# A change to a kernel

A Trainium2 kernel in raw Bass. Each change is traced through the code before it is run; then its result is given, and at the end why.

## The inputs

The reference program's inputs, by name, type and shape:

~~~text
L0_attn_hidden_states: float32 [2, 512, 512]
L0_attn_w_qa: float32 [512, 192]
L0_attn_g_qa: float32 [192]
L0_attn_w_qb: float32 [192, 6144]
L0_attn_w_kva: float32 [512, 128]
L0_attn_g_kva: float32 [64]
L0_attn_w_kvb: float32 [64, 8192]
L0_attn_w_o: float32 [4096, 512]
L0_ffn_lora_A: float32 [8, 16, 512]
L0_ffn_lora_B: float32 [8, 512, 16]
L0_ffn_W: float32 [512, 512]
L0_ffn_bias: float32 [512]
L0_ffn_lora_weights: float32 [8]
L0_c: float32 [2, 512]
L0_wmod: float32 [512, 3072]
~~~

## The kernel

This version passes the check below. Parts that the changes do not touch are left out, as marked.

~~~python
from contextlib import ExitStack
import numpy as np
import concourse.bass as bass
from concourse import mybir
B, S, H = 2, 512, 512
NH = 32
QR, KVR, RD, ND, VD = 192, 64, 64, 128, 128
P = 128
QT = S // P
TT = B * QT
HC = H // P
QRB = QR - P
PAIRS = NH // 2
UNITS = 2 * B
TILES = UNITS * QT
LP = QR + KVR + RD
LW = LP + QRB
WQ_COLS = 2 * P + KVR
WO_COLS = P + H
SCALING = (ND + RD) ** -0.5
EPS_LN, EPS_RMS = 1e-5, 1e-6
SHIFT_A, SCALE_A, GATE_A, SHIFT_B, SCALE_B, GATE_B = range(6)
LEAD_LOAD_WQ = 36
LEAD_ABSORB = 29
LEAD_SPLIT = 29
LEAD_Q = 24
LEAD_Q_RAW = 23
LEAD_Q_COS = 22
LEAD_ROPE = 22
LEAD_Q_HI = 21
LEAD_Q_LO = 20
LEAD_S = 18
LEAD_EXP = 17
LEAD_NORM = 16
LEAD_T = 15
LEAD_LOW = 14
LEAD_LOAD_WO = 13
LEAD_PV = 11
LEAD_X = 10
LEAD_X_HI = 9
LEAD_X_LO = 8
LEAD_VO = 1
OUT_SLOTS = (5, 6, 7, 9, 10, 11, 13, 14)
LORA_SLOTS = (5, 7, 9, 11)
RAMP = 3
def build(nc, x, w_lat, g_lat_q, g_lat_k, wq_pack, rope_pack, wo_pack, lora_a, lora_b, lora_w,
          w_ffn_t, bias, c_t, w_mod, ident_in, rope_q, rope_k, out):
    fp32 = mybir.dt.float32
    f32r = mybir.dt.float32r
    ALU = mybir.AluOpType
    ACT = mybir.ActivationFunctionType
    AX_X = mybir.AxisListType.X
    x_v = x.rearrange("b (t p) d -> p b t d", p=P)
    out_v = out.rearrange("b (t p) d -> p (b t) d", p=P)
    w_mod_v = w_mod.rearrange("(c p) (s n) -> s p c n", p=P, s=6)
    ctx = ExitStack()
    with ctx:
        def sb(name, shape, dt=fp32, where=ctx):
            return where.enter_context(nc.sbuf_tensor(name, shape, dt))
        def sem(name):
            return ctx.enter_context(nc.semaphore(name))
# ... lines 62 to 69 left out
        gates = sb("gates", [P, 2, B, H])
# ... lines 71 to 83 left out
        qb_lo = sb("qb_lo", [P, B, S], f32r)
        first = ExitStack()
        w_l = sb("w_l", [P, HC, LP], where=first)
        tok = sb("tok", [P, TT, LW], where=first)
        kp = sb("kp", [P, TT, P], where=first)
        c_col = sb("c_col", [P, HC, B], where=first)
        e_col = sb("e_col", [P, HC, B], where=first)
        spare = 3 * QT * S - (HC * LP + TT * LW + TT * P + 2 * HC * B)
        sb("spare", [P, spare], where=first)
        wm = sb("wm", [P, 4, HC, H], where=first)
        first.close()
        pt_hi = sb("pt_hi", [P, 2, QT, S], f32r)
        pt_lo = sb("pt_lo", [P, 2, QT, S], f32r)
        x_low = sb("x_low", [P, B, S])
        x_f = sb("x_f", [P, B, S])
        x_hi = sb("x_hi", [P, B, S], f32r)
        x_lo = sb("x_lo", [P, B, S], f32r)
        m_hi = sb("m_hi", [P, H], f32r)
        m_lo = sb("m_lo", [P, H], f32r)
        wo_in = sb("wo_in", [P, 2, WO_COLS])
# ... lines 104 to 114 left out
        s_bc = sb("s_bc", [P, HC, B, P])
# ... lines 116 to 119 left out
        gate_abs = sb("gate_abs", [P, 2, B, H])
# ... lines 121 to 128 left out
        ps = [ctx.enter_context(nc.psum_tensor(f"ps{i}", [P, S], fp32)) for i in range(8)]
        s_bank, t_bank = ps[0:2], ps[2:4]
        pv_bank = ps[4:6]
        out_bank = ps[6]
# ... lines 133 to 135 left out
        ld_mod = [sem(f"ld_mod{i}") for i in range(6)]
# ... lines 137 to 141 left out
        mod_used = [sem(f"mod_used{i}") for i in range(2)]
        mod2_done = sem("mod2_done")
# ... lines 144 to 146 left out
        gate_done, gate_copied, att_gates_ready, ffn_gates_ready, lora_b_ready, lora_done, w_eff_ready = (
            sem(n) for n in ("gate_done", "gate_copied", "att_gates_ready", "ffn_gates_ready", "lora_b_ready", "lora_done", "w_eff_ready"))
# ... lines 149 to 159 left out
        t_done, t_hi_ready, t_lo_ready, pv_done, x_low_ready, x_ready, x_hi_ready, x_lo_ready = (
            sem(n) for n in ("t_done", "t_hi_ready", "t_lo_ready", "pv_done", "x_low_ready", "x_ready", "x_hi_ready",
                             "x_lo_ready"))
        vo_done, m_hi_ready, m_lo_ready, o_done, o_added = (
            sem(n) for n in ("vo_done", "m_hi_ready", "m_lo_ready", "o_done", "o_added"))
        block = ctx.enter_context(nc.Block())
        def item(it, slot, lead, per_step=TILES):
            ahead, local = divmod(slot + lead, per_step)
            step = it + ahead
            if isinstance(step, int) and not 0 <= step < PAIRS:
                return None
            return step, local
        def is_first(at):
            return isinstance(at[0], int) and at[0] == 0
        def wait_count(eng, semaphore, count):
            if not isinstance(count, int) or count > 0:
                eng.wait_ge(semaphore, count)
        def run_steps(eng, step):
            for it in range(-RAMP, 0):
                step(it)
            with eng.Fori(0, PAIRS - RAMP) as it:
                step(it)
            for it in range(PAIRS - RAMP, PAIRS):
                step(it)
        def finish_gate(engine, link, kind):
            gate, mag = (t[:, kind, :, :].rearrange("p b n -> p (b n)") for t in (gates, gate_abs))
            engine.tensor_scalar(mag, mag, 0.25, None, ALU.max)
            link(engine.tensor_scalar(gate, gate, 0.0, None, ALU.is_ge))
            link(engine.tensor_scalar(gate, gate, 2.0, -1.0, ALU.mult, ALU.add))
            return engine.tensor_tensor(gate, gate, mag, ALU.mult)
        def last_out_bank(tt):
            return (ps[6], ps[0])[tt % 2]
        def turn_banks(tt):
            return (ps[1:3], ps[4:6])[tt % 2]
        def ffn_bank(tt):
            return (ps[3], ps[7])[tt % 2]
        def gate_bank(i):
            return (ps[4], ps[5], ps[6], ps[4])[i]
        def unit_of(tile):
            return tile // QT, tile % QT
        def head_batch(u):
            return divmod(u, B)
        def half(hl):
            return slice(hl * KVR, (hl + 1) * KVR)
        def on_scalar(tile):
            return tile % QT == QT - 1
        def normed_by(tile, g):
            before = sum(on_scalar(k) == on_scalar(tile) for k in range(tile + 1))
            each = TILES // QT if on_scalar(tile) else TILES - TILES // QT
            return (normed_act if on_scalar(tile) else normed), each * g + before
        @block.sync
        def _(sp):
            def load_wq(g):
                sp.dma_start(wq_in[:, :, :], wq_pack[g]).then_inc(ld_wq, 16)
                for ab in range(2):
                    sp.dma_start(w_f[:, :, ab, KVR:P], rope_pack[g][:, :, ab]).then_inc(ld_wq, 16)
            sp.dma_start(c_col[:, :, :], c_t.rearrange("(c p) b -> p c b", p=P)).then_inc(ld_c, 16)
            sp.dma_start(ident[:, :], ident_in).then_inc(ld_ident, 16)
            sp.dma_start(xs[:, 0:QT, :], x_v[:, 0]).then_inc(ld_x[0], 16)
            sp.dma_start(wm[:, 0], w_mod_v[SCALE_A]).then_inc(ld_mod[SCALE_A], 16)
            sp.dma_start(wm[:, 1], w_mod_v[SHIFT_A]).then_inc(ld_mod[SHIFT_A], 16)
            sp.dma_start(w_l[:, :, :], w_lat.rearrange("(c p) n -> p c n", p=P)).then_inc(ld_wl, 16)
            sp.dma_start(xs[:, QT:TT, :], x_v[:, 1]).then_inc(ld_x[1], 16)
            load_wq(0)
            sp.dma_start(ropek[:, :, :, :], rope_k).then_inc(ld_small, 16)
            sp.dma_start(ropeq[:, :, :], rope_q).then_inc(ld_small, 16)
            sp.dma_start(gq[:, :], g_lat_q).then_inc(ld_small, 16)
            sp.dma_start(gk[:, :], g_lat_k.partition_broadcast(P)).then_inc(ld_small, 16)
            sp.dma_start(bias_b[:, :], bias.partition_broadcast(P)).then_inc(ld_small, 16)
            sp.dma_start(wm[:, 3], w_mod_v[GATE_A]).then_inc(ld_mod[GATE_A], 16)
            sp.wait_ge(mod_used[0], 1)
            sp.dma_start(wm[:, 0], w_mod_v[SHIFT_B]).then_inc(ld_mod[SHIFT_B], 16)
            sp.wait_ge(mod_used[1], 1)
            sp.dma_start(wm[:, 1], w_mod_v[GATE_B]).then_inc(ld_mod[GATE_B], 16)
            sp.dma_start(wm[:, 2], w_mod_v[SCALE_B]).then_inc(ld_mod[SCALE_B], 16)
            sp.dma_start(lora_a_sb[:, :], lora_a).then_inc(ld_lora, 16)
            sp.dma_start(lora_b_sb[:, :], lora_b).then_inc(ld_lora, 16)
            sp.dma_start(lora_w_sb[:, :], lora_w).then_inc(ld_lora, 16)
            sp.dma_start(w_eff[:, :, :], w_ffn_t.rearrange("(c p) n -> p c n", p=P)).then_inc(ld_lora, 16)
            def step(it):
                for slot in range(TILES):
                    at = item(it, slot, LEAD_LOAD_WQ)
                    if at and at[1] == 0 and not is_first(at):
                        g, _ = at
                        wait_count(sp, wl_ready, 2 * g)
                        wait_count(sp, wb_ready, 2 * g)
                        load_wq(g)
                    at = item(it, slot, LEAD_LOAD_WO)
                    if at and at[1] == 0:
                        g, _ = at
                        wait_count(sp, vo_done, g)
                        if is_first(at):
                            sp.wait_ge(gate_done, B)
                        sp.dma_start(wo_in[:, :, :], wo_pack[g]).then_inc(ld_wo, 16)
                    at = item(it, slot, LEAD_Q_RAW)
                    if at and at[1] % QT == 0:
                        g, tile = at
                        n = UNITS * g + tile // QT
                        sp.wait_ge(q_raw_ready, n + 1)
                        sp.dma_start(q_rot[64:96, :], q_raw[96:128, :]).then_inc(rot_moved, 16)
                        sp.dma_start(q_rot[96:128, :], q_raw[64:96, :]).then_inc(rot_moved, 16)
            sp.wait_ge(rot_clear, 1)
            run_steps(sp, step)
            for tt in range(TT):
                sp.wait_ge(y_ready, tt + 1)
                sp.dma_start(out_v[:, tt, :], acc[:, tt, :]).then_inc(stored, 16)
            sp.wait_ge(stored, 16 * TT)
        @block.tensor
        def _(pe):
            mm = nc.tensor.matmul
            def turn_x(b, ready, count, done, banks):
                pe.wait_ge(ready, count)
                for c in range(HC):
                    for t in range(QT):
                        last = nc.tensor.transpose(banks[c][:, t * P:(t + 1) * P],
                                                   acc[:, QT * b + t, c * P:(c + 1) * P], ident[:, :])
                    last.then_inc(done, 1)
            def mod_columns(bank, place, buf, section, done, chunks=range(HC)):
                pe.wait_ge(ld_mod[section], 16)
                for n in chunks:
                    col = (place * HC + n) * B
                    for k in range(HC):
                        last = mm(bank[:, col:col + B], wm[:, buf, k, n * P:(n + 1) * P], s_col[:, k, :],
                                  start=(k == 0), stop=(k == HC - 1))
                last.then_inc(done, 1)
            def absorb():
                for hl in range(2):
                    for ab in range(2):
                        col = (2 * hl + ab) * KVR
                        last = mm(q_bank[:, col:col + KVR], wq_in[:, hl, ab * P:(ab + 1) * P],
                                  wq_in[:, hl, 2 * P:WQ_COLS], start=True, stop=True)
                last.then_inc(absorbed, 1)
            def turn_latents(b):
                pe.wait_ge(kq_ready, b + 1)
                for j in range(3):
                    for t in range(QT):
                        tt = QT * b + t
                        src = kp[:, tt, :] if j == 0 else tok[:, tt, (j - 1) * P:j * P]
                        last = nc.tensor.transpose(ps[j][:, t * P:(t + 1) * P], src, ident[:, :])
                    last.then_inc(kq_turned, 1)
# ... lines 300 to 324 left out
            def project(it, m, bank):
                b, t = divmod(m, QT)
                if m == 0:
                    pe.wait_ge(m_lo_ready, it + 1)
                if t == 0:
                    pe.wait_ge(x_hi_ready, B * it + b + 1)
                    pe.wait_ge(x_lo_ready, B * it + b + 1)
                cols = slice(t * P, (t + 1) * P)
                mm(bank[:, :], x_lo[:, b, cols], m_hi[:, :], start=True, stop=False)
                mm(bank[:, :], x_hi[:, b, cols], m_lo[:, :], start=False, stop=False)
                mm(bank[:, :], x_hi[:, b, cols], m_hi[:, :], start=False, stop=True).then_inc(o_done, 1)
            def ramp_work(it, slot):
                if it == -2 and slot == 11:
                    turn_latents(1)
                if it == -2 and slot == 12:
                    pe.wait_ge(kqt_lo, 6)
                    pe.wait_ge(kc_ready, B)
                if it == -2 and slot >= TILES // 2:
                    i, k0 = (slot - TILES // 2) // 2, slot % 2 * (HC // 2)
                    kind, b = divmod(i, B)
                    if k0 == 0:
                        pe.wait_ge(ld_mod[(GATE_A, GATE_B)[kind]], 16)
                        pe.wait_ge(silu_bc, 1)
                        if i == 3:
                            pe.wait_ge(gate_copied, 2)
                    for k in range(k0, k0 + HC // 2):
                        last = mm(gate_bank(i)[:, :], s_bc[:, k, b, :], wm[:, (3, 1)[kind], k, :],
                                  start=(k == 0), stop=(k == HC - 1))
                    if k0:
                        last.then_inc(gate_done, 1)
                if it == -1 and slot < 4:
                    place, odd = divmod(slot, 2)
                    if slot == 0:
                        pe.wait_ge(gate_copied, 2 * 2 * B)
                    mod_columns(out_bank, place, (2, 0)[place], (SCALE_B, SHIFT_B)[place], mod2_done,
                                range(2 * odd, 2 * odd + 2))
                if it == -1 and slot in LORA_SLOTS:
                    c = LORA_SLOTS.index(slot)
                    if c == 0:
                        pe.wait_ge(lora_b_ready, 1)
                        pe.wait_ge(modc_ready, 2)
                    else:
                        pe.wait_ge(w_eff_ready, c)
                    mm(out_bank[:, :], lora_a_sb[:, c * P:(c + 1) * P], lora_b_sb[:, :],
                       start=True, stop=True).then_inc(lora_done, 1)
            def step(it):
                for slot in range(TILES):
# ... lines 372 to 385 left out
                    if at:
# ... lines 387 to 389 left out
                        if t == 0:
                            pe.wait_ge(q_hi_ready, UNITS * g + u + 1)
                            pe.wait_ge(q_lo_ready, UNITS * g + u + 1)
                        wait_count(pe, exp_done, n - 1)
                        bank, cols, b = s_bank[tile % 2], slice(t * P, (t + 1) * P), head_batch(u)[1]
# ... lines 395 to 399 left out
                    if at and at[1] == 0 and not is_first(at):
                        g, _ = at
                        pe.wait_ge(ld_wq, 48 * (g + 1))
                        wait_count(pe, q_cos_ready, UNITS * (g - 1) + UNITS - 1)
                        absorb()
                    at = item(it, slot, LEAD_Q)
                    if at and at[1] % QT == 0:
# ... lines 407 to 413 left out
                        if u == UNITS - 1:
                            pe.wait_ge(w_copied, min(g + 2, PAIRS) if isinstance(g, int) else g + 2)
                        else:
                            wait_count(pe, q_cos_ready, n)
# ... lines 418 to 424 left out
                    if at:
# ... lines 426 to 437 left out
                        if t == QT - 1:
                            last.then_inc(pv_done, 1)
                    if slot in OUT_SLOTS and item(it, slot, 0) and not (isinstance(it, int) and it == PAIRS - 1):
                        m = OUT_SLOTS.index(slot)
                        if m:
                            pe.wait_ge(o_added, TT + TT * it + m)
                        project(it, m, out_bank)
                    for hl in range(2):
                        at = item(it, slot, LEAD_VO - 2 * hl)
                        if at and at[1] == 0:
                            g, _ = at
                            if hl == 0:
                                pe.wait_ge(ld_wo, 16 * (g + 1))
                                pe.wait_ge(o_added, TT + TT * g)
                            last = mm(out_bank[:, :], wo_in[:, hl, 0:P], wo_in[:, hl, P:WO_COLS],
                                      start=(hl == 0), stop=(hl == 1))
                            if hl == 1:
                                last.then_inc(vo_done, 1)
            run_steps(pe, step)
            for k in range(TT + 4):
                if k < TT:
                    if k >= 2:
                        pe.wait_ge(o_added, TT + TT * (PAIRS - 1) + k - 1)
                    project(PAIRS - 1, k, last_out_bank(k))
                if 0 <= k - 3 < TT:
                    tt = k - 3
                    pe.wait_ge(xn2_ready, tt + 1)
                    if tt >= 2:
                        pe.wait_ge(ht2_first, HC // 2 * (tt - 1))
                        pe.wait_ge(ht2_second, HC // 2 * (tt - 1))
                    for c in range(HC):
                        last = nc.tensor.transpose(turn_banks(tt)[c // 2][:, c % 2 * P:(c % 2 + 1) * P],
                                                   acc[:, tt, c * P:(c + 1) * P], ident[:, :])
                        if c % 2:
                            last.then_inc(xt2_done, 1)
                if 0 <= k - 4 < TT:
                    tt = k - 4
                    b, t = divmod(tt, QT)
                    pe.wait_ge(ht2_first, HC // 2 * (tt + 1))
                    pe.wait_ge(ht2_second, HC // 2 * (tt + 1))
                    if tt == 0:
                        pe.wait_ge(w_eff_ready, HC)
                    if tt >= 2:
                        pe.wait_ge(y_gated, tt - 1)
                    for c in range(HC):
                        last = mm(ffn_bank(tt)[:, :], h_t[:, b, c, t * P:(t + 1) * P], w_eff[:, c, :],
                                  start=(c == 0), stop=(c == HC - 1))
                    last.then_inc(ffn_done, 1)
        @block.vector
        def _(dve):
            v = nc.vector
            chain = [0]
            def link(ins):
                chain[0] += 1
                ins.then_inc(ve, 1)
                dve.wait_ge(ve, chain[0])
            def layer_norm(b, var_done, sd_done, xn_done):
# ... lines 495 to 505 left out
                for tt in tiles:
                    v.tensor_scalar(acc[:, tt, :], xs[:, tt, :], mv[:, tt, 0:1], rs[:, tt:tt + 1],
                                    ALU.subtract, ALU.mult).then_inc(xn_done, 1)
            def modulate(b, c, bank, turned, count, kind, done):
                dve.wait_ge(turned, count)
                v.tensor_scalar(h_t[:, b, c, :], bank[:, :], modc[:, 2 * kind, c, b:b + 1],
                                modc[:, 2 * kind + 1, c, b:b + 1], ALU.mult, ALU.add).then_inc(done, 1)
            dve.wait_ge(ld_c, 16)
            dve.wait_ge(e_ready, 1)
# ... lines 515 to 521 left out
            dve.wait_ge(silu_ready, 1)
            v.tensor_copy(s_bc[:, :, :, :], s_col[:, :, :].unsqueeze(3).broadcast_to((P, HC, B, P))).then_inc(silu_bc, 1)
            dve.wait_ge(mod_used[1], 1)
            v.tensor_scalar(modc[:, 0], ps[7][:, 0:HC * B].rearrange("p (n b) -> p n b", b=B), 1.0, None, ALU.add)
            link(v.tensor_copy(modc[:, 1], ps[7][:, HC * B:2 * HC * B].rearrange("p (n b) -> p n b", b=B)))
# ... lines 527 to 531 left out
            def copy_tokens(b):
                for t in range(QT):
                    tt = QT * b + t
                    dve.wait_ge(tok_done, tt + 1)
                    v.tensor_copy(tok[:, tt, 0:QR], ps[tt][:, 0:QR])
                    last = v.tensor_copy(tok[:, tt, QR:LW], ps[tt][:, P:LP])
                last.then_inc(tok_copied, 1)
            def latents(b):
                tiles = slice(QT * b, QT * b + QT)
                dve.wait_ge(tok_copied, b + 1)
                kr = tok[:, tiles, 2 * P + KVR:LW]
                v.tensor_tensor(kp[:, tiles, KVR:P], kr, ropek[:, 0], ALU.mult)
                v.tensor_tensor(k_rot[:, :, 0:RD // 2], kr[:, :, RD // 2:RD], ropek[:, 1, :, 0:RD // 2], ALU.mult)
                link(v.tensor_tensor(k_rot[:, :, RD // 2:RD], kr[:, :, 0:RD // 2], ropek[:, 1, :, RD // 2:RD], ALU.mult))
                v.tensor_tensor(kp[:, tiles, KVR:P], kp[:, tiles, KVR:P], k_rot[:, :, :], ALU.add)
                dve.wait_ge(nrm_ready, b + 1)
                v.tensor_scalar(nrm[:, tiles, 0], nrm[:, tiles, 0], QR ** -0.5, EPS_RMS, ALU.mult, ALU.add)
                link(v.tensor_scalar(nrm[:, tiles, 1], nrm[:, tiles, 1], KVR ** -0.5, EPS_RMS, ALU.mult, ALU.add))
                link(v.reciprocal(ssq[:, tiles, :], nrm[:, tiles, :]))
                for tt in range(QT * b, QT * b + QT):
                    v.scalar_tensor_tensor(kp[:, tt, 0:KVR], tok[:, tt, 2 * P:2 * P + KVR], ssq[:, tt, 1:2],
                                           gk[:, :], ALU.mult, ALU.mult)
                for tt in range(QT * b, QT * b + QT):
                    last = v.tensor_scalar(tok[:, tt, 0:2 * P], tok[:, tt, 0:2 * P], ssq[:, tt, 0:1], None, ALU.mult)
                last.then_inc(kq_ready, 1)
                dve.wait_ge(kq_ready, b + 1)
                link(v.tensor_copy(kc[:, b, :, 0:KVR], kp[:, tiles, 0:KVR]))
                v.tensor_tensor(kc[:, b, :, KVR:P], kp[:, tiles, 0:KVR], kc[:, b, :, 0:KVR].bitcast(fp32),
                                ALU.subtract).then_inc(kc_ready, 1)
            def low_parts(b):
                dve.wait_ge(kqt_hi, 3 * b + 1)
                v.tensor_tensor(kt_lo[:, b, :], ps[0][:, :], kt_hi[:, b, :].bitcast(fp32),
                                ALU.subtract).then_inc(kqt_lo, 1)
                for j, (hi, lo) in enumerate(((qa_hi, qa_lo), (qb_hi, qb_lo))):
                    dve.wait_ge(kqt_hi, 3 * b + 2 + j)
                    v.scalar_tensor_tensor(lo[:, b, :], ps[1 + j][:, :], gq[:, j:j + 1],
                                           hi[:, b, :].bitcast(fp32), ALU.mult, ALU.subtract).then_inc(kqt_lo, 1)
# ... lines 569 to 572 left out
            dve.wait_ge(ld_lora, 16 * 4)
            v.tensor_scalar(lora_b_sb[:, :], lora_b_sb[:, :], lora_w_sb[:, 0:1], 2.0, ALU.mult,
                            ALU.mult).then_inc(lora_b_ready, 1)
            v.nop().then_inc(o_added, TT)
            def ramp_work(it, slot):
                if it == -2 and slot == 6:
                    latents(1)
                if it == -2 and slot == 11:
                    low_parts(1)
                if it == -1 and slot == 4:
                    dve.wait_ge(mod2_done, 4)
                    v.tensor_scalar(modc[:, 2], out_bank[:, 0:HC * B].rearrange("p (n b) -> p n b", b=B),
                                    1.0, None, ALU.add)
                    link(v.tensor_copy(modc[:, 3], out_bank[:, HC * B:2 * HC * B].rearrange("p (n b) -> p n b", b=B)))
                    v.nop().then_inc(modc_ready, 1)
                if it == -1 and slot - 1 in LORA_SLOTS:
                    c = LORA_SLOTS.index(slot - 1)
                    dve.wait_ge(lora_done, c + 1)
                    v.tensor_tensor(w_eff[:, c, :], out_bank[:, :], w_eff[:, c, :], ALU.add).then_inc(w_eff_ready, 1)
            def step(it):
                for slot in range(TILES):
# ... lines 594 to 596 left out
                    if at:
                        g, tile = at
                        u, t = unit_of(tile)
                        dve.wait_ge(t_hi_ready, TILES * g + tile + 1)
                        v.tensor_tensor(pt_lo[:, u % 2, :, t * P:(t + 1) * P],
                                        t_bank[tile % 2][:, :].rearrange("p (j q) -> p j q", q=P),
                                        pt_hi[:, u % 2, :, t * P:(t + 1) * P].bitcast(fp32),
                                        ALU.subtract).then_inc(t_lo_ready, 1)
                    if slot - 1 in OUT_SLOTS and item(it, slot, 0) and not (isinstance(it, int) and it == PAIRS - 1):
                        m = OUT_SLOTS.index(slot - 1)
                        dve.wait_ge(o_done, TT + TT * it + m + 1)
                        if m == 0 and isinstance(it, int):
                            dve.wait_ge(acc_zero, 1)
                        v.tensor_tensor(acc[:, m, :], out_bank[:, :], acc[:, m, :], ALU.add).then_inc(o_added, 1)
                    at = item(it, slot, LEAD_EXP)
                    if at:
                        g, tile = at
                        dve.wait_ge(exp_done, TILES * g + tile + 1)
                        v.reciprocal(row_rec[:, tile % 4:tile % 4 + 1],
                                     row_sum[:, tile % 4:tile % 4 + 1]).then_inc(rec_ready, 1)
                    at = item(it, slot, LEAD_S)
                    if at:
                        g, tile = at
                        dve.wait_ge(s_done, TILES * g + tile + 1)
                        v.reduce_max(neg_max[:, tile % 4:tile % 4 + 1], s_bank[tile % 2][:, :], AX_X,
                                     negate=True).then_inc(max_ready, 1)
# ... lines 623 to 631 left out
                    if at and at[1] % QT == QT - 1:
                        g, tile = at
                        u, _ = unit_of(tile)
                        hl, b = head_batch(u)
                        dve.wait_ge(x_low_ready, UNITS * g + u + 1)
                        if hl == 0:
                            wait_count(dve, x_lo_ready, B * (g - 1) + b + 1)
# ... lines 639 to 654 left out
            for k in range(TT + 5):
                if k < TT:
                    tt = k
                    dve.wait_ge(o_done, TT + TT * (PAIRS - 1) + tt + 1)
                    if tt == 0:
                        dve.wait_ge(att_gates_ready, 1)
                    v.tensor_tensor(acc[:, tt, :], last_out_bank(tt)[:, :], acc[:, tt, :], ALU.add).then_inc(o_added, 1)
                    dve.wait_ge(o_added, TT + TT * (PAIRS - 1) + tt + 1)
                    v.tensor_tensor(acc[:, tt, :], acc[:, tt, :], gates[:, 0, tt // QT, :],
                                    ALU.mult).then_inc(att_gated, 1)
# ... lines 665 to 675 left out
                        v.tensor_scalar(h_t[:, b, c, t * P:(t + 1) * P], turn_banks(tt)[0][:, c * P:(c + 1) * P],
                                        modc[:, 2, c, b:b + 1], modc[:, 3, c, b:b + 1],
                                        ALU.mult, ALU.add).then_inc(ht2_first, 1)
                if 0 <= k - 1 < TT:
                    tt = k - 1
                    dve.wait_ge(sd2_ready, tt + 1)
                    link(v.reciprocal(rs[:, tt:tt + 1], sd[:, tt:tt + 1]))
                    v.scalar_tensor_tensor(sd[:, tt:tt + 1], mv[:, tt, 0:1], -1.0, rs[:, tt:tt + 1],
                                           ALU.mult, ALU.mult).then_inc(rs2_ready, 1)
                if k == 2:
                    dve.wait_ge(gate_copied, 2 * 2 * B)
                    finish_gate(v, link, 1).then_inc(ffn_gates_ready, 1)
                if 0 <= k - 5 < TT:
                    tt = k - 5
                    dve.wait_ge(ffn_done, tt + 1)
                    if tt == 0:
                        dve.wait_ge(ffn_gates_ready, 1)
                    v.tensor_tensor(acc[:, tt, :], ffn_bank(tt)[:, :], gates[:, 1, tt // QT, :],
                                    ALU.mult).then_inc(y_gated, 1)
        @block.scalar
        def _(act):
            a = nc.scalar
            def modulate(b, c, bank, turned, count, kind, done):
                act.wait_ge(turned, count)
                a.activation(h_t[:, b, c, :], bank[:, :], ACT.Identity, scale=modc[:, 2 * kind, c, b:b + 1],
                             bias=modc[:, 2 * kind + 1, c, b:b + 1]).then_inc(done, 1)
            def copy_absorbed(g):
                act.wait_ge(absorbed, g + 1)
                wait_count(act, wl_ready, 2 * g)
                wait_count(act, wb_ready, 2 * g)
                a.activation(w_f[:, :, :, 0:KVR],
                             q_bank[:, 0:4 * KVR].rearrange("p (h a c) -> p h a c", h=2, a=2),
                             ACT.Copy).then_inc(w_copied, 1)
            act.wait_ge(ld_c, 16)
            a.activation(e_col[:, :, :], c_col[:, :, :], ACT.Exp, scale=-1.0).then_inc(e_ready, 1)
            for b in range(B):
# ... lines 712 to 718 left out
            def squares(b):
                act.wait_ge(tok_copied, b + 1)
                for t in range(QT):
                    tt = QT * b + t
                    a.activation(junk[:, tt, 0:QR], tok[:, tt, 0:QR], ACT.Square, accum_out=ssq[:, tt, 0:1])
                    last = a.activation(junk[:, tt, QR:QR + KVR], tok[:, tt, 2 * P:2 * P + KVR], ACT.Square,
                                        accum_out=ssq[:, tt, 1:2])
                last.then_inc(ssq_ready, 1)
                act.wait_ge(ssq_ready, b + 1)
                tiles = slice(QT * b, QT * b + QT)
                a.activation(nrm[:, tiles, :], ssq[:, tiles, :], ACT.Sqrt).then_inc(nrm_ready, 1)
            def high_parts(b):
                act.wait_ge(kq_turned, 3 * b + 1)
                a.activation(kt_hi[:, b, :], ps[0][:, :], ACT.Copy).then_inc(kqt_hi, 1)
                for j, hi in enumerate((qa_hi, qb_hi)):
                    act.wait_ge(kq_turned, 3 * b + 2 + j)
                    a.activation(hi[:, b, :], ps[1 + j][:, :], ACT.Identity,
                                 scale=gq[:, j:j + 1]).then_inc(kqt_hi, 1)
            squares(0)
            high_parts(0)
            squares(1)
            def step(it):
                for slot in range(TILES):
                    if isinstance(it, int) and it == -2 and slot == 11:
                        high_parts(1)
                    if isinstance(it, int) and it < 0:
                        i, odd = divmod(TILES * (it + 2) + slot - TILES // 2 - 2, 2)
                        if 0 <= i < 2 * B and not odd:
                            act.wait_ge(gate_done, i + 1)
                            gate, mag = gates[:, i // B, i % B, :], gate_abs[:, i // B, i % B, :]
                            a.activation(gate, gate_bank(i)[:, :], ACT.Copy).then_inc(gate_copied, 1)
                            a.activation(mag, gate_bank(i)[:, :], ACT.Abs).then_inc(gate_copied, 1)
                    at = item(it, slot, LEAD_EXP)
                    if at:
                        g, tile = at
                        n = TILES * g + tile
                        r = tile % 4
                        act.wait_ge(max_ready, n + 1)
                        wait_count(act, t_done, n - 3)
                        a.activation(probs[:, r, :], s_bank[tile % 2][:, :], ACT.Exp, bias=neg_max[:, r:r + 1],
                                     accum_out=row_sum[:, r:r + 1]).then_inc(exp_done, 1)
                    at = item(it, slot, LEAD_NORM)
                    if at and on_scalar(at[1]):
                        g, tile = at
                        r = tile % 4
                        act.wait_ge(rec_ready, TILES * g + tile + 1)
                        a.activation(probs[:, r, :], probs[:, r, :], ACT.Copy,
                                     scale=row_rec[:, r:r + 1]).then_inc(normed_act, 1)
                    at = item(it, slot, LEAD_Q_RAW)
                    if at and at[1] % QT == 0:
# ... lines 769 to 772 left out
                        wait_count(act, q_added, n)
                        a.activation(q_raw[KVR:P, :], q_bank[KVR:P, :], ACT.Copy).then_inc(q_raw_ready, 1)
                    at = item(it, slot, LEAD_T)
                    if at:
                        g, tile = at
                        u, t = unit_of(tile)
                        if t == 0:
                            wait_count(act, pv_done, UNITS * g + u - 1)
                        act.wait_ge(t_done, TILES * g + tile + 1)
                        a.activation(pt_hi[:, u % 2, :, t * P:(t + 1) * P],
                                     t_bank[tile % 2][:, :].rearrange("p (j q) -> p j q", q=P),
                                     ACT.Copy).then_inc(t_hi_ready, 1)
                    at = item(it, slot, LEAD_X)
                    if at and at[1] % QT == QT - 1:
                        g, tile = at
                        u, _ = unit_of(tile)
                        hl, b = head_batch(u)
                        act.wait_ge(pv_done, UNITS * g + u + 1)
                        a.activation(x_low[half(hl), b, :], pv_bank[u % 2][KVR:P, :], ACT.Copy).then_inc(x_low_ready, 1)
                    at = item(it, slot, LEAD_VO - 3)
                    if at and at[1] == 0:
                        g, _ = at
                        act.wait_ge(vo_done, g + 1)
                        a.activation(m_hi[:, :], out_bank[:, :], ACT.Copy).then_inc(m_hi_ready, 1)
                    at = item(it, slot, LEAD_ABSORB)
                    if at and at[1] == 0 and not is_first(at):
                        copy_absorbed(at[0])
                    at = item(it, slot, LEAD_X_HI)
                    if at and at[1] % QT == QT - 1 and at[1] // QT >= B:
                        g, tile = at
                        hl, b = head_batch(tile // QT)
                        act.wait_ge(x_ready, UNITS * g + tile // QT + 1)
                        act.wait_ge(o_done, TT * g + QT * (b + 1))
                        a.activation(x_hi[:, b, :], x_f[:, b, :], ACT.Copy).then_inc(x_hi_ready, 1)
                    at = item(it, slot, LEAD_Q_HI)
                    if at and at[1] % QT == 0:
# ... lines 809 to 812 left out
                        wait_count(act, s_done, QT * (n - 1))
                        a.activation(q_hi[:, u % 2, :], q_f[:, :], ACT.Copy).then_inc(q_hi_ready, 1)
            run_steps(act, step)
            for k in range(TT + 2):
# ... lines 817 to 822 left out
                    act.wait_ge(xt2_done, 2 * tt + 2)
                    for c in range(HC // 2, HC):
                        a.activation(h_t[:, b, c, t * P:(t + 1) * P], turn_banks(tt)[1][:, (c - 2) * P:(c - 1) * P],
                                     ACT.Identity, scale=modc[:, 2, c, b:b + 1],
                                     bias=modc[:, 3, c, b:b + 1]).then_inc(ht2_second, 1)
                if k < TT:
                    act.wait_ge(rs2_ready, k + 1)
                    a.activation(acc[:, k, :], xs[:, k, :], ACT.Identity, scale=rs[:, k:k + 1],
                                 bias=sd[:, k:k + 1]).then_inc(xn2_ready, 1)
        @block.gpsimd
        def _(pool):
            gp = nc.gpsimd
            chain = [0]
            def link(ins):
                chain[0] += 1
                ins.then_inc(pool_step, 1)
                pool.wait_ge(pool_step, chain[0])
            link(gp.memset(one[:, :], 1.0))
            gp.memset(q_rot[:, :], 0.0).then_inc(rot_clear, 1)
            pool.wait_ge(xt_done, TT)
            gp.memset(acc[:, :, :], 0.0).then_inc(acc_zero, 1)
            def step(it):
                for slot in range(TILES):
                    if isinstance(it, int) and it == PAIRS - 1 and slot == 1:
                        pool.wait_ge(gate_copied, 2 * 2 * B)
                        finish_gate(gp, link, 0).then_inc(att_gates_ready, 1)
                    at = item(it, slot, LEAD_EXP)
                    if at and not on_scalar(at[1]):
                        g, tile = at
                        r = tile % 4
                        pool.wait_ge(rec_ready, TILES * g + tile + 1)
                        gp.tensor_tensor(probs[:, r, :], probs[:, r, :],
                                         row_rec[:, r:r + 1].broadcast_to((P, S)), ALU.mult).then_inc(normed, 1)
                    at = item(it, slot, LEAD_ROPE)
                    if at and at[1] % QT == 0:
                        g, tile = at
                        n = UNITS * g + tile // QT
                        pool.wait_ge(rot_moved, 32 * (n + 1))
                        gp.tensor_tensor(q_rot[:, :], q_rot[:, :], ropeq[:, 1, :],
                                         ALU.mult).then_inc(q_rotated, 1)
                        pool.wait_ge(q_rotated, n + 1)
                        pool.wait_ge(q_cos_ready, n + 1)
                        gp.tensor_tensor(q_f[:, :], q_f[:, :], q_rot[:, :],
                                         ALU.add).then_inc(q_added, 1)
                    at = item(it, slot, LEAD_Q_LO)
                    if at and at[1] % QT == 0:
                        g, tile = at
                        u, _ = unit_of(tile)
                        pool.wait_ge(q_hi_ready, UNITS * g + u + 1)
                        gp.tensor_tensor(q_lo[:, u % 2, :], q_f[:, :], q_hi[:, u % 2, :].bitcast(fp32),
                                         ALU.subtract).then_inc(q_lo_ready, 1)
                    at = item(it, slot, LEAD_X_LO)
                    if at and at[1] % QT == QT - 1 and at[1] // QT >= B:
                        g, tile = at
                        b = tile // QT % B
                        pool.wait_ge(x_hi_ready, B * g + b + 1)
                        gp.tensor_tensor(x_lo[:, b, :], x_f[:, b, :], x_hi[:, b, :].bitcast(fp32),
                                         ALU.subtract).then_inc(x_lo_ready, 1)
                    for hl in range(2):
                        at = item(it, slot, LEAD_SPLIT - 4 * hl)
                        if at and at[1] == 0:
                            g, _ = at
                            if hl == 0:
                                pool.wait_ge(w_copied, g + 1)
                                pool.wait_ge(ld_wq, 48 * (g + 1))
                            wait_count(pool, q_done, UNITS * (g - 1) + 2 * hl + 2)
                            gp.tensor_tensor(wh[:, hl, :, :].rearrange("p a c -> p (a c)"),
                                             w_f[:, hl, :, :].rearrange("p a c -> p (a c)"),
                                             one[:, :].broadcast_to((P, 2 * P)), ALU.mult).then_inc(wh_done, 1)
                            pool.wait_ge(wh_done, 2 * g + hl + 1)
                            gp.tensor_tensor(wl[:, hl, :], w_f[:, hl, 0, :], wh[:, hl, 0, :].bitcast(fp32),
                                             ALU.subtract).then_inc(wl_ready, 1)
            run_steps(pool, step)
            for k in range(TT + 6):
                if k < TT:
                    pool.wait_ge(att_gated, k + 1)
                    gp.tensor_tensor(xs[:, k, :], xs[:, k, :], acc[:, k, :], ALU.add).then_inc(res_ready, 1)
                if k == 3:
                    pool.wait_ge(att_gates_ready, 1)
                    pool.wait_ge(ffn_gates_ready, 1)
                    pool.wait_ge(ld_small, 16 * 5)
                    for b in range(B):
                        last = gp.tensor_tensor(gate_bias[:, b, :], gates[:, 1, b, :], bias_b[:, :], ALU.mult)
                    link(last)
                if 0 <= k - 4 < TT:
                    tt = k - 4
                    pool.wait_ge(xn2_ready, tt + 1)
                    gp.tensor_tensor(xs[:, tt, :], xs[:, tt, :], gate_bias[:, tt // QT, :],
                                     ALU.add).then_inc(xb_ready, 1)
                if 0 <= k - 6 < TT:
                    tt = k - 6
                    pool.wait_ge(y_gated, tt + 1)
                    pool.wait_ge(xb_ready, tt + 1)
                    gp.tensor_tensor(acc[:, tt, :], acc[:, tt, :], xs[:, tt, :], ALU.add).then_inc(y_ready, 1)
def rope_tables():
    exponent = np.arange(0, RD, 2, dtype=np.float32) / np.float32(RD)
    inv_freq = np.float32(1.0) / np.power(10000.0, exponent.astype(np.float64)).astype(np.float32)
    angle = np.outer(np.arange(S, dtype=np.float32), inv_freq).astype(np.float32).astype(np.float64)
    cos = np.concatenate([np.cos(angle)] * 2, -1)
    sin = np.concatenate([-np.sin(angle), np.sin(angle)], -1)
    on_q = np.zeros((P, 2, S), np.float64)
    on_q[:KVR, 0] = SCALING
    on_q[KVR:, 0], on_q[KVR:, 1] = cos.T * SCALING, sin.T * SCALING
    on_k = np.stack([cos, sin]).reshape(2, QT, P, RD).transpose(2, 0, 1, 3)
    return on_q.astype(np.float32), np.ascontiguousarray(on_k.astype(np.float32))
def kernel(**inputs):
# ... lines 929 to 940 left out
    def pairs(t):
        return t.reshape(PAIRS, 2, *t.shape[1:]).swapaxes(1, 2)
# ... lines 943 to 947 left out
    arrays = {
        "x": a["attn_hidden_states"],
        "w_lat": np.concatenate([w_qa, a["attn_w_kva"]], 1),
        "g_lat_q": np.stack([g_qa[:P], np.tile(g_qa[P:], 2)], 1),
# ... lines 952 to 968 left out
    args = [nc.dram_tensor(name, value.shape, mybir.dt.from_np(value.dtype), kind="ExternalInput").ap()
            for name, value in arrays.items()]
    out = nc.dram_tensor("out", (B, S, H), mybir.dt.float32, kind="ExternalOutput").ap()
# ... lines 972 to 974 left out
~~~

## The check

Each version is built for the chip and then run in the instruction-level simulator with its race detector on. The run must end, and the outputs must be finite and agree with the reference within bounds. A version can fail by a data race, a semaphore race, a deadlock, NaN or inf, wrong values, a read of memory that it has not written, or a refusal by the build. The simulator fills memory that was never written with NaN and refuses most reads of bytes that still belong to an earlier tile.

## Change 1, to the kernel above

~~~diff
--- before.py
+++ after.py
@@ -41,7 +41,7 @@
 LEAD_X_LO = 8
 LEAD_VO = 1
 OUT_SLOTS = (5, 6, 7, 9, 10, 11, 13, 14)
-LORA_SLOTS = (5, 7, 9, 11)
+LORA_SLOTS = (8, 10, 12, 14)
 RAMP = 3
 def build(nc, x, w_lat, g_lat_q, g_lat_k, wq_pack, rope_pack, wo_pack, lora_a, lora_b, lora_w,
           w_ffn_t, bias, c_t, w_mod, ident_in, rope_q, rope_k, out):
@@ -91,6 +91,8 @@
         spare = 3 * QT * S - (HC * LP + TT * LW + TT * P + 2 * HC * B)
         sb("spare", [P, spare], where=first)
         wm = sb("wm", [P, 4, HC, H], where=first)
+        first.close()
+        wm_gate = sb("wm_gate", [P, HC, H], where=first)
         first.close()
         pt_hi = sb("pt_hi", [P, 2, QT, S], f32r)
         pt_lo = sb("pt_lo", [P, 2, QT, S], f32r)
@@ -194,7 +196,7 @@
         def ffn_bank(tt):
             return (ps[3], ps[7])[tt % 2]
         def gate_bank(i):
-            return (ps[4], ps[5], ps[6], ps[4])[i]
+            return (ps[4], ps[5], ps[3], ps[7])[i]
         def unit_of(tile):
             return tile // QT, tile % QT
         def head_batch(u):
@@ -229,8 +231,6 @@
             sp.dma_start(wm[:, 3], w_mod_v[GATE_A]).then_inc(ld_mod[GATE_A], 16)
             sp.wait_ge(mod_used[0], 1)
             sp.dma_start(wm[:, 0], w_mod_v[SHIFT_B]).then_inc(ld_mod[SHIFT_B], 16)
-            sp.wait_ge(mod_used[1], 1)
-            sp.dma_start(wm[:, 1], w_mod_v[GATE_B]).then_inc(ld_mod[GATE_B], 16)
             sp.dma_start(wm[:, 2], w_mod_v[SCALE_B]).then_inc(ld_mod[SCALE_B], 16)
             sp.dma_start(lora_a_sb[:, :], lora_a).then_inc(ld_lora, 16)
             sp.dma_start(lora_b_sb[:, :], lora_b).then_inc(ld_lora, 16)
@@ -260,6 +260,8 @@
                         sp.dma_start(q_rot[96:128, :], q_raw[64:96, :]).then_inc(rot_moved, 16)
             sp.wait_ge(rot_clear, 1)
             run_steps(sp, step)
+            sp.wait_ge(pv_done, UNITS * PAIRS - 1)
+            sp.dma_start(wm_gate[:, :, :], w_mod_v[GATE_B]).then_inc(ld_mod[GATE_B], 16)
             for tt in range(TT):
                 sp.wait_ge(y_ready, tt + 1)
                 sp.dma_start(out_v[:, tt, :], acc[:, tt, :]).then_inc(stored, 16)
@@ -333,31 +335,29 @@
                 mm(bank[:, :], x_lo[:, b, cols], m_hi[:, :], start=True, stop=False)
                 mm(bank[:, :], x_hi[:, b, cols], m_lo[:, :], start=False, stop=False)
                 mm(bank[:, :], x_hi[:, b, cols], m_hi[:, :], start=False, stop=True).then_inc(o_done, 1)
+            def gate_half(i, weights, odd):
+                for k in range(odd * HC // 2, (odd + 1) * HC // 2):
+                    last = mm(gate_bank(i)[:, :], s_bc[:, k, i % B, :], weights[:, k, :],
+                              start=(k == 0), stop=(k == HC - 1))
+                if odd:
+                    last.then_inc(gate_done, 1)
             def ramp_work(it, slot):
                 if it == -2 and slot == 11:
                     turn_latents(1)
                 if it == -2 and slot == 12:
                     pe.wait_ge(kqt_lo, 6)
                     pe.wait_ge(kc_ready, B)
-                if it == -2 and slot >= TILES // 2:
-                    i, k0 = (slot - TILES // 2) // 2, slot % 2 * (HC // 2)
-                    kind, b = divmod(i, B)
-                    if k0 == 0:
-                        pe.wait_ge(ld_mod[(GATE_A, GATE_B)[kind]], 16)
+                if it == -2 and 8 <= slot < 12:
+                    b, odd = divmod(slot - 8, 2)
+                    if slot == 8:
+                        pe.wait_ge(ld_mod[GATE_A], 16)
                         pe.wait_ge(silu_bc, 1)
-                        if i == 3:
-                            pe.wait_ge(gate_copied, 2)
-                    for k in range(k0, k0 + HC // 2):
-                        last = mm(gate_bank(i)[:, :], s_bc[:, k, b, :], wm[:, (3, 1)[kind], k, :],
-                                  start=(k == 0), stop=(k == HC - 1))
-                    if k0:
-                        last.then_inc(gate_done, 1)
-                if it == -1 and slot < 4:
-                    place, odd = divmod(slot, 2)
-                    if slot == 0:
-                        pe.wait_ge(gate_copied, 2 * 2 * B)
-                    mod_columns(out_bank, place, (2, 0)[place], (SCALE_B, SHIFT_B)[place], mod2_done,
-                                range(2 * odd, 2 * odd + 2))
+                    gate_half(b, wm[:, 3], odd)
+                piece = TILES * (it + 1) + slot + 2
+                if 0 <= piece < 2 * HC:
+                    place, n = divmod(piece, HC)
+                    place = 1 - place
+                    mod_columns(out_bank, place, (2, 0)[place], (SCALE_B, SHIFT_B)[place], mod2_done, (n,))
                 if it == -1 and slot in LORA_SLOTS:
                     c = LORA_SLOTS.index(slot)
                     if c == 0:
@@ -459,6 +459,11 @@
                     if k >= 2:
                         pe.wait_ge(o_added, TT + TT * (PAIRS - 1) + k - 1)
                     project(PAIRS - 1, k, last_out_bank(k))
+                if k in (1, 2):
+                    if k == 1:
+                        pe.wait_ge(ld_mod[GATE_B], 16)
+                    for odd in range(2):
+                        gate_half(B + k - 1, wm_gate, odd)
                 if 0 <= k - 3 < TT:
                     tt = k - 3
                     pe.wait_ge(xn2_ready, tt + 1)
@@ -477,6 +482,7 @@
                     pe.wait_ge(ht2_second, HC // 2 * (tt + 1))
                     if tt == 0:
                         pe.wait_ge(w_eff_ready, HC)
+                        pe.wait_ge(gate_copied, 2 * 2 * B)
                     if tt >= 2:
                         pe.wait_ge(y_gated, tt - 1)
                     for c in range(HC):
@@ -579,8 +585,8 @@
                     latents(1)
                 if it == -2 and slot == 11:
                     low_parts(1)
-                if it == -1 and slot == 4:
-                    dve.wait_ge(mod2_done, 4)
+                if it == -1 and slot == 6:
+                    dve.wait_ge(mod2_done, 2 * HC)
                     v.tensor_scalar(modc[:, 2], out_bank[:, 0:HC * B].rearrange("p (n b) -> p n b", b=B),
                                     1.0, None, ALU.add)
                     link(v.tensor_copy(modc[:, 3], out_bank[:, HC * B:2 * HC * B].rearrange("p (n b) -> p n b", b=B)))
@@ -682,7 +688,7 @@
                     link(v.reciprocal(rs[:, tt:tt + 1], sd[:, tt:tt + 1]))
                     v.scalar_tensor_tensor(sd[:, tt:tt + 1], mv[:, tt, 0:1], -1.0, rs[:, tt:tt + 1],
                                            ALU.mult, ALU.mult).then_inc(rs2_ready, 1)
-                if k == 2:
+                if k == 3:
                     dve.wait_ge(gate_copied, 2 * 2 * B)
                     finish_gate(v, link, 1).then_inc(ffn_gates_ready, 1)
                 if 0 <= k - 5 < TT:
@@ -699,6 +705,11 @@
                 act.wait_ge(turned, count)
                 a.activation(h_t[:, b, c, :], bank[:, :], ACT.Identity, scale=modc[:, 2 * kind, c, b:b + 1],
                              bias=modc[:, 2 * kind + 1, c, b:b + 1]).then_inc(done, 1)
+            def copy_gate(i):
+                act.wait_ge(gate_done, i + 1)
+                gate, mag = gates[:, i // B, i % B, :], gate_abs[:, i // B, i % B, :]
+                a.activation(gate, gate_bank(i)[:, :], ACT.Copy).then_inc(gate_copied, 1)
+                a.activation(mag, gate_bank(i)[:, :], ACT.Abs).then_inc(gate_copied, 1)
             def copy_absorbed(g):
                 act.wait_ge(absorbed, g + 1)
                 wait_count(act, wl_ready, 2 * g)
@@ -742,12 +753,8 @@
                     if isinstance(it, int) and it == -2 and slot == 11:
                         high_parts(1)
                     if isinstance(it, int) and it < 0:
-                        i, odd = divmod(TILES * (it + 2) + slot - TILES // 2 - 2, 2)
-                        if 0 <= i < 2 * B and not odd:
-                            act.wait_ge(gate_done, i + 1)
-                            gate, mag = gates[:, i // B, i % B, :], gate_abs[:, i // B, i % B, :]
-                            a.activation(gate, gate_bank(i)[:, :], ACT.Copy).then_inc(gate_copied, 1)
-                            a.activation(mag, gate_bank(i)[:, :], ACT.Abs).then_inc(gate_copied, 1)
+                        if it == -2 and slot in (10, 12):
+                            copy_gate(slot // 2 - 5)
                     at = item(it, slot, LEAD_EXP)
                     if at:
                         g, tile = at
@@ -829,6 +836,8 @@
                     act.wait_ge(rs2_ready, k + 1)
                     a.activation(acc[:, k, :], xs[:, k, :], ACT.Identity, scale=rs[:, k:k + 1],
                                  bias=sd[:, k:k + 1]).then_inc(xn2_ready, 1)
+                if k < B:
+                    copy_gate(B + k)
         @block.gpsimd
         def _(pool):
             gp = nc.gpsimd
@@ -844,7 +853,7 @@
             def step(it):
                 for slot in range(TILES):
                     if isinstance(it, int) and it == PAIRS - 1 and slot == 1:
-                        pool.wait_ge(gate_copied, 2 * 2 * B)
+                        pool.wait_ge(gate_copied, 2 * B)
                         finish_gate(gp, link, 0).then_inc(att_gates_ready, 1)
                     at = item(it, slot, LEAD_EXP)
                     if at and not on_scalar(at[1]):
@@ -897,15 +906,15 @@
                 if k < TT:
                     pool.wait_ge(att_gated, k + 1)
                     gp.tensor_tensor(xs[:, k, :], xs[:, k, :], acc[:, k, :], ALU.add).then_inc(res_ready, 1)
-                if k == 3:
+                if k == 5:
                     pool.wait_ge(att_gates_ready, 1)
                     pool.wait_ge(ffn_gates_ready, 1)
                     pool.wait_ge(ld_small, 16 * 5)
                     for b in range(B):
                         last = gp.tensor_tensor(gate_bias[:, b, :], gates[:, 1, b, :], bias_b[:, :], ALU.mult)
                     link(last)
-                if 0 <= k - 4 < TT:
-                    tt = k - 4
+                if 0 <= k - 5 < TT:
+                    tt = k - 5
                     pool.wait_ge(xn2_ready, tt + 1)
                     gp.tensor_tensor(xs[:, tt, :], xs[:, tt, :], gate_bias[:, tt // QT, :],
                                      ALU.add).then_inc(xb_ready, 1)
~~~

### Trace

1. The diff, hunk by hunk.
 - `LORA_SLOTS` becomes (8, 10, 12, 14). This moves the LoRA matmuls in `out_bank` (ps[6]) and the DVE adds at slot+1.
 - New `wm_gate` [P,4,512] lies at the base of the `first` region, under `pt_hi`.
 - `gate_bank` is now ps[4], ps[5], ps[3], ps[7].
 - SP drops the `mod_used[1]` wait and the early GATE_B load. GATE_B now goes into `wm_gate` after `pv_done` >= 63.
 - PE: new `gate_half`; GATE_A at it=-2 slots 8..11; mod columns in eight pieces; gates 2 and 3 in the tail; a `gate_copied` wait before the FFN.
 - DVE: the modc step moves to slot 6 with `mod2_done` 8; `finish_gate` moves to k==3.
 - ACT: `copy_gate` at it=-2 slots 10 and 12, and at tail k=0, 1.
 - Pool: its gate wait drops to 4; the bias work moves to k==5, and the bias adds become k-5.

2. Where does `wm_gate` lie? It takes 4*512*4 = 8192 bytes from the base. `pt_hi[:,0]` takes 4*512*4 = 8192 bytes from the same base, so the overlay is exactly half 0. There are 4*16 = 64 units. Even ones use half 0, the last being unit 62. `pv_done` >= 63 means units 0..62 are finished, and PE completes matmuls in program order, as the Trainium skill's TensorE page says. Unit 63 uses half 1. The SP wait before the load closes this.

3. Does the GATE_B load deadlock? SP issues it before its `y_ready` waits. PE waits `ld_mod[GATE_B]` only in its tail, after every `pv_done` increment. There is no cycle.

4. SCALE_B goes to `wm[:,2]`, which had no earlier occupant, so losing the `mod_used[1]` wait exposes no printed access to that buffer. `wm[:,1]` is not reloaded.

5. Mod columns: piece = 16*(it+1)+slot+2. Piece 0 is it=-2 slot 14, piece 1 slot 15, pieces 2 and 3 are it=-1 slots 0 and 1; all four are place 1, SHIFT_B, `wm[:,0]`. Pieces 4..7 are slots 2..5, place 0, SCALE_B, `wm[:,2]`. That gives eight increments of `mod2_done`, and DVE waits for 8 at slot 6.
 `wm[:,0]` starts at 24576 bytes, which is `pt_lo[:,1]`. Its first user is tile 4, at about slot 6 of it=-1, through `t_hi_ready` and a `t_done` that PE raises after slot 1. Swapping the places keeps this safe. `wm[:,2]` is `x_hi`/`x_lo`, first written at it=0 slot 2.

6. Is ps[6] free at it=-2 slot 14? PE's slot 11 `turn_latents(1)` waits `kq_ready` 2, which DVE raises after all the token copies. Yes.

7. The old `pe.wait_ge(gate_copied, 2 * 2 * B)` at it=-1 slot 0 is gone. PV writes ps[4] from slot 5 of it=-1. ACT copies gates 0 and 1 at it=-2 slots 10 and 12, before its `pt_hi` writes at it=-1 slot 1 and later. PV consumes that `pt_hi`; its own waits are left out. The DVE subtraction waits `t_hi_ready`, so any wait on `t_lo_ready` orders the copies too. No fault is shown here.

8. LoRA against the next user of `out_bank`. PE issues c=0..3 at it=-1 slots 8, 10, 12, 14. DVE reads at slots 9, 11, 13, 15: `v.tensor_tensor(w_eff[:, c, :], out_bank[:, :], w_eff[:, c, :], ALU.add)`. For c=1..3 PE waits `w_eff_ready` >= c, so the first three reads precede the next LoRA matmul. Who orders the fourth read, in DVE's slot 15?
 The next writer of ps[6] is VO: `item(it, slot, LEAD_VO - 2 * hl)`. With hl=0, it=-1, slot=15: divmod(16, 16) = (1, 0), so step 0, local 0. PE thus issues VO for pair 0 in slot 15 of it=-1, with `start=(hl == 0)` true, into `out_bank`.
 Its waits are `ld_wo` >= 16 and `o_added` >= TT + 0 = 8. The prologue's `v.nop().then_inc(o_added, TT)` has already supplied 8. Neither wait covers `w_eff_ready` = 4. PE's only wait for that value is in the tail (`pe.wait_ge(w_eff_ready, HC)`).

9. Could another PE wait in slots 14 and 15 imply DVE's slot 15 add? The printed leads give these reaches:
 - S at slot 15: 15+18 = 33, tile 1 of pair 1, n=17, `exp_done` >= 16. Tile 15's max is DVE work at slot 13 (13+18 = 31).
 - Transposes at lead 15: tile 14; its reciprocal is DVE slot 13 (13+17 = 30). Bank reuse needs the low part of tile 12, DVE slot 14 if LEAD_LOW is that lead (14+14 = 28).
 - PV at lead 11: tile 10, in the unit that ends with tile 11, whose low part is at DVE slot 13 (13+14 = 27).
 - Q falls on slots 0, 4, 8, 12 and absorb on slot 3, so neither is in slot 15.
 The furthest reach is slot 14. The wait lines of transposes and PV are left out, so this rests on their leads.

10. How was the old placement ordered? The last LoRA was at slot 11 and its add at DVE slot 12. PE's slot 15 waits reach DVE slots 13 and 14, past that add. The new placement moves the add to slot 15, beyond every such reach. In steady state slot 14's projection and slot 15's add are covered because `TT + TT * g` counts the eighth add; for g=0 that count is only the initial nop. The ramp therefore lacks the cover that the steady loop has.

11. Consequence: PE's VO write and DVE's read of ps[6] are unordered. This is the same bank and the same partitions, which the Trainium skill's PSUM page treats as a `PSUM_COLLISION` hazard when simultaneous. If VO lands first, `w_eff[:, 3]` gets wrong sums as well.

12. Tail gates: gate 2 goes to ps[3] and gate 3 to ps[7], and `ffn_bank` reuses both after `gate_copied` 8. ACT copies at k=0, 1 after `rs2_ready` 1 and 2, which DVE raises at k=1 and 2. DVE's k==3 wait follows, so there is no cycle. Pool's `gate_copied` 4 covers kind 0, all it touches at that point.

13. Pool's k==5 waits `ffn_gates_ready`, raised at DVE k==3. The xs adds at k-5 wait `xn2_ready`, and the final adds at k-6 follow in order. These hold.

14. Weighing: the one fault is step 8, an unordered PE write and DVE read of `out_bank` at the end of it=-1. It needs no unusual schedule to be unordered; wrong values would be only its consequence. The forecast is a data race on ps[6]. The remaining doubt is a left-out PE wait that might reach DVE's slot 15.

Verdict before the run: it fails with a data race (chance of passing: 11 in 100).

### Result

The version failed with a data race.

~~~text
PsumBankConflict: PSUM bank conflict (core 0): DVE READ(ps6) and the earlier PE WRITE(ps6) both use PSUM bank 6, partitions 0-31, and nothing orders them: the earlier instruction is PE instruction #339 and engine DVE is only synchronized with PE instructions through #327.
Prior Instruction I-672 :  PE Matmult wait:S[o_added]>=8 out=[dt.float32@ps6_set:[[512, 128], [1, 512]]] in=[dt.float32@wo_in_set+128:[[1280, 128], [1, 512]], dt.float32@wo_in_set:[[1280, 128], [1, 128]]] start_tensor_calc=True stop_tensor_calc=False tile_size=(128, 128) tile_position=(0, 0) 
Current Instruction I-2165 : DVE TensorTensor wait:S[lora_done]>=4 out=[dt.float32@w_eff_set+1536:[[2048, 128], [1, 512]]] in=[dt.float32@ps6_set:[[512, 128], [1, 512]], dt.float32@w_eff_set+1536:[[2048, 128], [1, 512]]] op=AluOpType.add  update:S[w_eff_ready]++1
~~~

## Trying a fix

Step 8 found it: PE #339 is VO's matmul, waiting only `o_added`>=8; the DVE add is the one after `lora_done`>=4, and DVE is synchronized only through PE #327. The first VO must wait for `w_eff_ready` to reach `HC`; the new `LORA_SLOTS` can then stay.

~~~diff
--- before.py
+++ after.py
@@ -450,4 +450,6 @@
                                 pe.wait_ge(ld_wo, 16 * (g + 1))
                                 pe.wait_ge(o_added, TT + TT * g)
+                                if is_first(at):
+                                    pe.wait_ge(w_eff_ready, HC)
                             last = mm(out_bank[:, :], wo_in[:, hl, 0:P], wo_in[:, hl, P:WO_COLS],
                                       start=(hl == 0), stop=(hl == 1))
~~~

The fourth `w_eff` add raises `w_eff_ready` to 4, so VO writes ps[6] only after all four reads. The risk is a deadlock: DVE must reach that add without PE work issued after VO. Its printed waits by slot 15 need only earlier PE items, and VO stands last in the printed step. `is_first` keeps the wait out of the loop. A second fault hidden in the tail gates remains possible, but the printed waits order them. Chance of passing: 85 in 100.

The patched version passed the check.

The run confirms that the added wait orders the reported pair, that the build does not deadlock and that the outputs agree; the patched version was not run on a chip. The patch cures the fault and keeps the new slots. The deadlock argument before the run covered only the printed waits; the run answers for the lines left out. The "must wait" above is too strong: by the printed waits, earlier `LORA_SLOTS`, with the last add back in slot 12, would restore the old cover, though no such slots were run with this change.

## Why change 1 failed

The deciding rule is that two engines' accesses to one PSUM bank need an order between them, direct or through other waits. The Trainium skill's PSUM page gives it per bank and 32-partition quadrant. Before the change, PE's score wait in slot 15 covered the last add through tile 15's maximum.

A run on a chip could go wrong, depending on timing: simultaneous accesses raise `PSUM_COLLISION`, and a VO write that lands before the read replaces the fourth LoRA product.

The trace in hindsight. Step 8 decided it, by naming the pair that the message reports. The furthest reach in step 9, slot 14, recounts correctly, and none arrives at the add in slot 15.

Step 9 rested on leads for the transpose and PV waits, and step 7 on PV waits left out. The message settles step 9's doubt: no left-out wait orders the reported pair. The patched version passed with the rest of the change as it was, so the check found no second fault there. Whether the wrong sums of step 11 would appear was not run to an output.

To carry over. When work in a pipeline moves to later slots, find the next access to its PSUM bank by an engine other than the one that made the work's last access. Check that a wait at or before it, on its own engine, reaches that last access, directly or through other waits. A counter prefilled for the first trip gives no such cover.
